# A change to a kernel

A Trainium2 kernel in raw Bass. Each change is traced through the code before it is run; then its result is given, and at the end why.

## The inputs

From the reference program:

~~~python
kernel_name = 'mk_seq_postln_d1_jaxref_r4_360aa1'
_drawn_inputs = setup_inputs
def setup_inputs(seed: int=0):
    np.random.seed(seed)
    _w = jnp.asarray
    def _L0_attn_setup():
        import math
        import jax, jax.numpy as jnp
        import numpy as np
        EPS_SUM = 1e-07
        EPS_NORM = 1e-12
        def _l2norm(x, axis):
            n = jnp.sqrt(jnp.sum(x * x, axis=axis, keepdims=True))
            return x / jnp.maximum(n, EPS_NORM)
        key = jax.random.key(seed)
        ks = jax.random.split(key, 5)
        b, N, C = (4, 1024, 256)
        x = jax.random.normal(ks[0], (b, N, C), dtype=jnp.float32)
        Wqkv = jax.random.normal(ks[1], (C, 3 * C), dtype=jnp.float32) / math.sqrt(C)
        bqkv = jax.random.normal(ks[2], (3 * C,), dtype=jnp.float32) * 0.01
        Wln = jax.random.normal(ks[3], (C, C), dtype=jnp.float32) / math.sqrt(C)
        bln = jax.random.normal(ks[4], (C,), dtype=jnp.float32) * 0.01
        return {'x': x, 'Wqkv': Wqkv, 'bqkv': bqkv, 'Wln': Wln, 'bln': bln}
    _L0_attn_in = _L0_attn_setup()
    def _L0_ffn_setup():
        import jax, jax.numpy as jnp
        import numpy as np
        B, S, D = (4, 1024, 256)
        E, H = (16, 128)
        key = jax.random.key(seed)
        k0, k1, k2, k3 = jax.random.split(key, 4)
        std = 1.0 / np.sqrt(D)
        input_tensor = jax.random.normal(k0, (B, S, D), dtype=jnp.float32)
        expert_sel = jax.random.normal(k1, (E, D), dtype=jnp.float32) * std
        keys = jax.random.normal(k2, (E, D, H), dtype=jnp.float32) * std
        values = jax.random.normal(k3, (E, H, D), dtype=jnp.float32) * (1.0 / np.sqrt(E * H))
        return {'input_tensor': input_tensor, 'expert_sel': expert_sel, 'keys': keys, 'values': values}
    _L0_ffn_in = _L0_ffn_setup()
    _d = {'L0_attn_x': _L0_attn_in['x'], 'L0_attn_Wqkv': _L0_attn_in['Wqkv'], 'L0_attn_bqkv': _L0_attn_in['bqkv'], 'L0_attn_Wln': _L0_attn_in['Wln'], 'L0_attn_bln': _L0_attn_in['bln'], 'L0_ffn_expert_sel': _L0_ffn_in['expert_sel'], 'L0_ffn_keys': _L0_ffn_in['keys'], 'L0_ffn_values': _L0_ffn_in['values']}
    _x0 = _d['L0_attn_x']
    _d['L0_attn_x'] = jax.random.normal(jax.random.fold_in(jax.random.key(seed), 1), (8, 1024, 256), dtype=_x0.dtype)
    del _x0
    return _d
def setup_inputs(seed=0):
    import zlib
    import numpy as np
    out = dict(_drawn_inputs(seed))
    spreads = {}
    factors = {'L0_attn_bln': 8.0}
    for name, (base, spread) in spreads.items():
        noise = np.random.default_rng([zlib.crc32(name.encode()), seed]).standard_normal(out[name].shape)
        drawn = base * np.exp(spread * noise) if base else spread * noise
        out[name] = jnp.asarray(drawn.astype(out[name].dtype))
    for name, factor in factors.items():
        out[name] = (out[name] * factor).astype(out[name].dtype)
    return out
~~~

## The kernel

This version passes the check below. Parts that the changes do not touch are left out, as marked.

~~~python
from contextlib import ExitStack
import concourse.bass as bass
from concourse import mybir
F32 = mybir.dt.float32
F32R = mybir.dt.float32r
ALU = mybir.AluOpType
ACT = mybir.ActivationFunctionType
AX_X = mybir.AxisListType.X
P = 128
B, N, C = 8, 1024, 256
E, H = 16, 128
M = C // P
T = N // P
GT = 4
GN = GT * P
G = T // GT
STEPS = G * E
LAG = 1
LOW = 32
EPS_SUM = 1e-7
EPS_NORM = 1e-12
EPS_LN = 1e-5
LIFT = 2.0 ** 20
WPIECES = 8
WPIECE = 2 * M * E * H // WPIECES
LOOP = dict(
    plan={
        0: [("QT", 2)], 1: [("QT", 3)], 2: [("OT", 0)], 3: [("OT", 1), ("Y", 4)],
        4: [("Y", 5)], 5: [("Y", 6), ("XT", 4)], 6: [("Y", 7), ("XT", 5)],
        7: [("XT", 6), ("QK", 0)], 8: [("XT", 7), ("QK", 1)], 9: [("GG", 0)], 10: [("QK", 2), ("GG", 1), ("LG", 1)],
        11: [("QK", 3)], 12: [("GG", 2)], 13: [("QK", 4), ("GG", 3)], 14: [("QK", 5)], 15: [("GG", 4)],
        16: [("QK", 6), ("GG", 5)], 17: [("QK", 7)], 18: [("OT", 0), ("GG", 6)],
        19: [("GG", 7), ("KS", 0)], 20: [("OT", 1)], 21: [("QT", 0), ("KV", 0)], 22: [("QT", 1)], 23: [("Y", 0)],
        24: [("Y", 1), ("XT", 0)], 25: [("Y", 2), ("XT", 1)], 26: [("Y", 3), ("XT", 2)], 27: [("XT", 3)],
        28: [("LG", 0)],
    },
    split_xT={4: 0, 8: 1},
    split_x={5: 0, 10: 1, 13: 2, 16: 3},
    bias_x={9: 0, 14: 1, 28: 2, 29: 3},
    scale_q={19: (0,), 20: (1,), 21: (2, 3), 30: (4, 5), 31: (6, 7)})
FIRST = dict(
    plan={
        7: [("QK", 0)], 8: [("QK", 1)], 9: [("QK", 2), ("GG", 0)], 10: [("QK", 3), ("GG", 1)],
        11: [("QK", 4), ("GG", 2)], 12: [("QK", 5), ("GG", 3)], 13: [("QK", 6), ("GG", 4)],
        14: [("QK", 7), ("GG", 5)], 15: [("GG", 6)], 16: [("GG", 7), ("KS", 0)], 17: [("KV", 0), ("QT", 0)],
        18: [("QT", 1)], 19: [("Y", 0)], 20: [("Y", 1), ("XT", 0)], 21: [("Y", 2), ("XT", 1)],
        22: [("Y", 3), ("XT", 2)], 23: [("XT", 3)], 24: [("LG", 0)],
    },
    split_xT={4: 0, 9: 1}, split_x={5: 0, 9: 1, 11: 2, 13: 3}, bias_x={16: 0, 17: 1, 27: 2, 28: 3},
    scale_q={16: (0, 1), 17: (2, 3), 25: (4, 5, 6, 7)})
RING_KINDS = ("QT", "Y", "XT", "LG", "OT", "KS", "KV")
FIRST_STEP = min(FIRST["split_xT"])
LAST_STEPS = 5
PIECE_STEPS = ((-1, 9), (-1, 12), (-1, 20), (-1, 22), (0, 1), (0, 3), (0, 5), (0, 7))
PIECE_LOADS = ((-1, 15), (-1, 16), (-1, 22), (-1, 23), (0, 2), (0, 3))
def batch_offset(kind, a):
    if kind in ("Y", "XT"):
        return int(a < GT)
    if kind == "QT":
        return int(a < T // 4)
    if kind == "LG":
        return 1 - a
    return 1
def schedule(it):
    return FIRST if isinstance(it, int) and it < 0 else LOOP
def stages(it, s):
    out = []
    for kind, a in schedule(it)["plan"].get(s, ()):
        if kind == "OT":
            g = 0 if s >= E else -1
            if 0 <= G * it + g < G * B:
                out.append((kind, a, g))
        elif 0 <= it + batch_offset(kind, a) < B:
            out.append((kind, a, batch_offset(kind, a)))
    return out
def ring_uses():
    return [(it, s, kind, a, off) for it in range(-1, B + 1) for s in range(STEPS)
            if not (it < 0 and s < FIRST_STEP) for kind, a, off in stages(it, s) if kind in RING_KINDS]
RING = ring_uses()
RING_AT = {u[:4]: n for n, u in enumerate(RING)}
def build_program(nc, x, xT, wqk, wvT, wln, b_qk, b_v, b_ln, esel, keys, values, ident_in, out):
    with ExitStack() as ctx:
        def sb(name, shape, dt=F32):
            return ctx.enter_context(nc.sbuf_tensor(name, shape, dt))
        def bank(name):
            return ctx.enter_context(nc.psum_tensor(name, [P, 512], F32))
        def sem(name):
            return ctx.enter_context(nc.semaphore(name))
# ... lines 89 to 97 left out
        ones = sb("ones", [P, P])
        eps_ln = sb("eps_ln", [P, 1])
        x_raw = sb("x_raw", [P, T, C])
        xT_raw = sb("xT_raw", [P, M, GN])
# ... lines 102 to 109 left out
        k_sum, k_sum_eps, k_scale = (sb(n, [P, 2]) for n in ("k_sum", "k_sum_eps", "k_scale"))
        k2_h, k2_l = sb("k2_h", [P, 2, C], F32R), sb("k2_l", [P, 2, C], F32R)
        k2_total, k4_total = sb("k2_total", [P, C]), sb("k4_total", [P, C])
        col_sums = sb("col_sums", [P, 4, 2])
        col_norm, col_scale = sb("col_norm", [P, M, 2]), sb("col_scale", [P, M, 2])
        gT_h, gT_l = k2_h, k2_l
        kvw_h, kvw_l = sb("kvw_h", [P, M, C], F32R), sb("kvw_l", [P, M, C], F32R)
        qT_h, qT_l = sb("qT_h", [P, 2, 2, M, P], F32R), sb("qT_l", [P, 2, 2, M, P], F32R)
        y = sb("y", [P, 2, C])
        y_stats, y_mv = sb("y_stats", [P, 2, 6]), sb("y_mv", [P, 2, 2])
        y_std, y_rstd = sb("y_std", [P, 2]), sb("y_rstd", [P, 2])
        kvw = y
        x1 = sb("x1", [P, T, C])
        x1T_h, x1T_l = sb("x1T_h", [P, G, M, GN], F32R), sb("x1T_l", [P, G, M, GN], F32R)
        sel = sb("sel", [E, GN])
        sel_rows = sb("sel_rows", [P, E // 4, GN])
        sel_all = sb("sel_all", [P, 2, GN])
        gated = sb("gated", [P, GN])
        gated_h, gated_l = sb("gated_h", [P, 2, GN], F32R), sb("gated_l", [P, 2, GN], F32R)
        oT = sb("oT", [P, M, GN])
        z = sb("z", [P, 2, 2, C])
        z_stats, z_mv = sb("z_stats", [P, 2, 2, 6]), sb("z_mv", [P, 2, 2, 2])
        z_std, z_rstd, z_shift = (sb(n, [P, 2, 2]) for n in ("z_std", "z_rstd", "z_shift"))
        w_stage = [oT[:].rearrange("p a n -> p (a n)"), z[:].rearrange("p a t c -> p (a t c)")]
        wqk_raw = x1[:, 0:4, :].rearrange("p (m a) c -> p m a c", m=M)
        wvT_raw, wln_raw = x1[:, 4:6, :], x1[:, 6:8, :]
        wqk_mean = sb("wqk_mean", [P, 6])
        bqk_raw = sel_all[:, 0].rearrange("p (a c) -> p a c", a=2)
        bln_raw = y[:, 1]
        bv_col = sb("bv_col", [P, M])
        bv_wide = y[:, 0].rearrange("p (m n) -> p m n", m=M)
        esel_raw = sb("esel_raw", [P, M, E])
        up_bank = [bank("up_bank0"), bank("up_bank1")]
        down_bank = [bank("down_bank0"), bank("down_bank1")]
        qk_bank, g_bank = bank("qk_bank"), bank("g_bank")
        ring_bank = [bank("ring_bank0"), bank("ring_bank1")]
        (w_qk_in, w_v_in, w_ln_in, bias_in, small_in) = map(sem, (
            "w_qk_in", "w_v_in", "w_ln_in", "bias_in", "small_in"))
        piece_in = [sem("piece_in0"), sem("piece_in1")]
        piece_hi, piece_lo = sem("piece_hi"), sem("piece_lo")
        setup_dve, means_made, setup_pe, setup_act, constants_set = map(sem, (
            "setup_dve", "means_made", "setup_pe", "setup_act", "constants_set"))
        x_in, xT_in = [sem("x_in0"), sem("x_in1")], sem("xT_in")
        xT_hi, xT_lo = sem("xT_hi"), sem("xT_lo")
        x_hi, x_lo, x_biased = map(sem, ("x_hi", "x_lo", "x_biased"))
        (qk_projected, qk_biased, q_squared, k_squared, q_fourth, k_eps, k_scaled, k_hi, k_fourth, k_lo,
         k_summed, k4_summed, g_added) = map(sem, (
             "qk_projected", "qk_biased", "q_squared", "k_squared", "q_fourth", "k_eps", "k_scaled",
             "k_hi", "k_fourth", "k_lo", "k_summed", "k4_summed", "g_added"))
        (q_lifted, q_rooted, q_floored, q_max, q_scale_set, g_hi, g_lo, cols_summed, cols_copied,
         cols_rooted, cols_inverted, kv_projected, cols_scaled) = map(sem, (
             "q_lifted", "q_rooted", "q_floored", "q_max", "q_scale_set", "g_hi", "g_lo", "cols_summed",
             "cols_copied", "cols_rooted", "cols_inverted", "kv_projected", "cols_scaled"))
        kv_summed, kv_hi, kv_lo = map(sem, ("kv_summed", "kv_hi", "kv_lo"))
        q_scaled = sem("q_scaled")
        q_transposed, qT_hi, qT_lo = map(sem, ("q_transposed", "qT_hi", "qT_lo"))
        (y_projected, y_added, y_stated, y_aggregated, y_rooted, y_inverted, x1_made, x1_transposed,
         x1T_hi, x1T_lo) = map(sem, (
             "y_projected", "y_added", "y_stated", "y_aggregated", "y_rooted", "y_inverted", "x1_made",
             "x1_transposed", "x1T_hi", "x1T_lo"))
        logits_made, logits_low, logits_summed, sel_made, rows_in = map(sem, (
            "logits_made", "logits_low", "logits_summed", "sel_made", "rows_in"))
        sel_spread, up_made, gate_applied, gated_hi, gated_lo, down_made = map(sem, (
# ... lines 173 to 179 left out
        def tile(b, t):
            return b * T + (t + 1)
        def pair(b, p):
            return b * (T // 2) + (p + 1)
        def half(b, h):
            return b * G + (h + 1)
        def out_pair(it, goff, p):
            return it * (2 * G) + (goff * 2 + p + 1)
        def at_least(eng, sm, count):
            if not isinstance(count, int) or count > 0:
                eng.wait_ge(sm, count)
        def stand_at(eng, sm, count):
            at_least(eng, sm, count)
            if not isinstance(count, int):
                eng.sem_inc(stood, 1)
        def ring_place(it, s, kind, a):
            rep = it if isinstance(it, int) else 1
            n = RING_AT[(rep, s, kind, a)]
            if n < 2:
                return ring_bank[n % 2], None, 0
            pit, ps, pkind, pa, poff = RING[n - 2]
            b = it + (pit - rep) + poff
            if pkind == "OT":
                return ring_bank[n % 2], z_added, out_pair(it + (pit - rep), poff, pa)
            read = {"QT": lambda: (qT_lo, pair(b, pa)), "Y": lambda: (y_added, tile(b, pa)),
                    "XT": lambda: (x1T_lo, tile(b, pa)), "LG": lambda: (logits_summed, half(b, pa)),
                    "KS": lambda: (cols_copied, b + 1), "KV": lambda: (kv_summed, b * M + M)}[pkind]()
            return (ring_bank[n % 2],) + read
        def ring_of(it, s, kind, a):
            rep = it if isinstance(it, int) else 1
            return ring_bank[RING_AT[(rep, s, kind, a)] % 2]
        def planned(it, s, kinds):
            return [(k, a, off) for k, a, off in stages(it if isinstance(it, int) else 1, s) if k in kinds]
        def has(it, off, lo=0):
            return not isinstance(it, int) or lo <= it + off < B
        def run(eng, step):
            for s in range(FIRST_STEP, STEPS):
                step(-1, s)
            for s in range(STEPS):
                step(0, s)
            with eng.Fori(1, B - 1) as it:
                for s in range(STEPS):
                    step(it, s)
            for s in range(STEPS):
                step(B - 1, s)
            for s in range(LAST_STEPS):
                step(B, s)
        def it_is(it, s, first):
            return isinstance(it, int) and it < 0 and s == first
        def step_exists(it, s, lag=0):
            return not isinstance(it, int) or 0 <= it * STEPS + s - lag < B * STEPS
        def step_no(it, s, lag=0):
            return it * STEPS + (s - lag)
        x_dram = x.rearrange("b (p t) c -> b p t c", t=T)
        out_dram = out.rearrange("b (p t) c -> b p t c", t=T)
        keys_flat = [keys_h[:].rearrange("p e m h -> p (e m h)"), keys_l[:].rearrange("p e m h -> p (e m h)")]
        vals_flat = [vals_h[:].rearrange("p e c -> p (e c)"), vals_l[:].rearrange("p e c -> p (e c)")]
        def piece(i, part):
            flat = (keys_flat, vals_flat)[i % 2]
            return flat[part][:, (i // 2) * WPIECE:(i // 2 + 1) * WPIECE]
        def first_group(it, g):
            return isinstance(it, int) and it == 0 and g == 0
        block = ctx.enter_context(nc.Block())
        @block.sync
        def _(sp):
            def load_half(it, h):
                at_least(sp, xT_lo, half(it + 1, h) - 1)
                sp.dma_start(xT_raw[:], xT[it + 1, :, h]).then_inc(xT_in, 16)
                at_least(sp, y_added, tile(it, GT * h + GT - 1))
                sp.dma_start(x_raw[:, GT * h:GT * h + GT],
                             x_dram[it + 1, :, GT * h:GT * h + GT]).then_inc(x_in[h], 16)
            def load_piece(i):
                src = (keys, values)[i % 2]
                sp.dma_start(w_stage[i % 2], src[:, (i // 2) * WPIECE:(i // 2 + 1) * WPIECE]
                             ).then_inc(piece_in[i % 2], 16)
            def store_pair(it, goff, p):
                at_least(sp, out_made, 2 * out_pair(it, goff, p))
                g = goff % G
                b = it + (goff - g) // G
                t = GT * g + 2 * p
                sp.dma_start(out_dram[b, :, t:t + 2], z[:, p]).then_inc(stored[p], 16)
            def move_rows(it, off, g):
                stand_at(sp, sel_made, half(it + off, g))
                at_least(sp, sel_spread, (it + off) * STEPS + g * E)
                for j in range(4):
                    sp.dma_start(sel_rows[0:P:32, j], sel[j:E:4, :]).then_inc(rows_in, 16)
# ... lines 266 to 277 left out
            def step(it, s):
                if isinstance(it, int) and (it, s) in PIECE_LOADS:
                    i = 2 + PIECE_LOADS.index((it, s))
                    sp.wait_ge(piece_lo, i - 1)
                    load_piece(i)
                if s == 0 and has(it, 1):
                    load_half(it, 0)
                if s == 7 and has(it, 1) and not (isinstance(it, int) and it < 0):
                    load_half(it, 1)
                for kind, a, off in planned(it, s, ("LG", "OT")):
                    if kind == "LG":
                        move_rows(it, off, a)
                    else:
# ... lines 291 to 295 left out
        def _(pool):
            nc.gpsimd.memset(ones[:], 1.0).then_inc(constants_set, 1)
            nc.gpsimd.memset(eps_ln[:], EPS_LN).then_inc(constants_set, 1)
            nc.gpsimd.memset(esel_h[:].bitcast(F32), 0.0).then_inc(constants_set, 1)
            nc.gpsimd.memset(esel_hl[:].bitcast(F32), 0.0).then_inc(constants_set, 1)
            def weights_lo(i):
                pool.wait_ge(piece_hi, i + 1)
                nc.gpsimd.tensor_tensor(piece(i, 1), w_stage[i % 2], piece(i, 0).bitcast(F32),
                                        ALU.subtract).then_inc(piece_lo, 1)
            for i in range(WPIECES):
                if PIECE_STEPS[i][0] < 0:
                    weights_lo(i)
            def spread_group(grp):
                pool.wait_ge(rows_in, grp * 64 + 64)
                for e in range(E):
                    stand_at(pool, gate_applied, grp * E + (e - 1))
                    i, j = divmod(e, 4)
                    nc.gpsimd.partition_broadcast(sel_all[:, e % 2], sel_rows[32 * i:32 * i + 1, j],
                                                  P).then_inc(sel_spread, 1)
                    if isinstance(grp, int) and grp == 0 and (0, e - 2) in PIECE_STEPS:
                        i = PIECE_STEPS.index((0, e - 2))
                        pool.wait_ge(sel_spread, e + 1)
                        weights_lo(i)
                        pool.wait_ge(piece_lo, i + 1)
# ... lines 320 to 324 left out
        def _(act):
            def copy(dst, src, **kw):
                return nc.scalar.activation(dst, src, ACT.Copy, **kw)
            def setup_hi():
                act.wait_ge(setup_dve, 3)
                copy(wqk_h[:], wqk_raw.rearrange("p m a c -> p m (a c)")).then_inc(setup_act, 1)
                act.wait_ge(setup_pe, 1)
                copy(wvl_h[:].rearrange("p m c -> p (m c)"), down_bank[0][:]).then_inc(setup_act, 1)
                act.wait_ge(constants_set, 4)
                act.wait_ge(small_in, 64)
                copy(esel_hl[:, :, 0:E], esel_raw[:])
                copy(esel_h[:, :, 0:E], esel_raw[:]).then_inc(setup_act, 1)
            def weights_hi(i):
                act.wait_ge(piece_in[i % 2], 16 * (i // 2 + 1))
                copy(piece(i, 0), w_stage[i % 2]).then_inc(piece_hi, 1)
            def split_hi(it, s):
                sch = schedule(it)
                if s in sch["split_xT"] and has(it, 1):
                    h = sch["split_xT"][s]
                    at_least(act, xT_in, (it + 1) * (16 * G) + 16 * (h + 1))
                    at_least(act, y_projected, tile(it, GT * h + GT - 1))
                    copy(xT_h[:, h], xT_raw[:]).then_inc(xT_hi, 1)
                if s in sch["split_x"] and has(it, 1):
                    i = sch["split_x"][s]
                    at_least(act, x_in[i // 2], (it + 1) * 16 + 16)
                    at_least(act, g_added, tile(it + 1, 2 * i - 1))
                    copy(x_h[:], x_raw[:, 2 * i:2 * i + 2]).then_inc(x_hi, 1)
            def squares(b, t):
                n = tile(b, t)
                act.wait_ge(qk_biased, n)
                at_least(act, q_transposed, pair(b - 1, t // 2))
                at_least(act, q_scale_set, b)
                nc.scalar.activation(q2[:, t], qk[:, 0:C], ACT.Square,
                                     accum_out=q_sum[:, t:t + 1]).then_inc(q_squared, 1)
                at_least(act, k_summed, n - 2)
                nc.scalar.activation(k2[:, t % 2], qk[:, C:2 * C], ACT.Square,
                                     accum_out=k_sum[:, t % 2:t % 2 + 1]).then_inc(k_squared, 1)
                act.wait_ge(q_squared, n)
                nc.scalar.activation(qk[:, 0:C], q2[:, t], ACT.Square,
                                     accum_out=q4_sum[:, t:t + 1]).then_inc(q_fourth, 1)
            def k_normalised_hi(b, t):
                n = tile(b, t)
                act.wait_ge(k_scaled, n)
                at_least(act, g_added, n - 2)
                at_least(act, kv_projected, b)
                copy(k2_h[:, t % 2], k2[:, t % 2], scale=k_scale[:, t % 2:t % 2 + 1]).then_inc(k_hi, 1)
                at_least(act, k4_summed, n - 1)
                nc.scalar.activation(k4[:], k2[:, t % 2], ACT.Square,
                                     scale=k_scale[:, t % 2:t % 2 + 1]).then_inc(k_fourth, 1)
            def early(it, s):
                for kind, t, off in planned(it, s - 1, ("QK", "KS", "LG")):
                    if kind == "LG":
                        act.wait_ge(logits_summed, half(it + off, t))
                        nc.scalar.activation(sel[:], sel[:], ACT.Sigmoid).then_inc(sel_made, 1)
                    elif kind == "QK":
                        k_normalised_hi(it + off, t)
                        if t == T - 1:
                            act.wait_ge(q_lifted, it + off + 1)
                            nc.scalar.activation(q_root[:], q4_lifted[:], ACT.Sqrt).then_inc(q_rooted, 1)
                    else:
                        act.wait_ge(cols_copied, it + off + 1)
                        nc.scalar.activation(col_norm[:], col_sums[:, 0:M], ACT.Sqrt).then_inc(cols_rooted, 1)
            def late(it, s):
                for kind, a, off in planned(it, s - 1, ("OT",)):
                    n = out_pair(it, off, a)
                    act.wait_ge(z_shift_made, n)
                    for i in range(2):
                        nc.scalar.activation(z[:, a, i], z[:, a, i], ACT.Identity, bias=z_shift[:, a, i:i + 1],
                                             scale=z_rstd[:, a, i:i + 1]).then_inc(out_made, 1)
                for kind, a, off in planned(it, s, ("QK", "GG", "KV", "QT", "Y", "XT", "LG", "OT")):
                    b = it + off
                    if kind == "QK":
                        squares(b, a)
                    elif kind == "GG" and a == T - 1:
                        act.wait_ge(g_added, tile(b, a))
                        copy(gT_h[:].rearrange("p m c -> p (m c)"), g_bank[:]).then_inc(g_hi, 1)
                    elif kind == "KV":
                        for m in range(M):
                            act.wait_ge(kv_summed, b * M + m + 1)
                            act.wait_ge(cols_scaled, b + 1)
                            at_least(act, y_projected, b * T)
                            copy(kvw_h[:, m], kvw[:, m], scale=col_scale[:, m, 0:1]).then_inc(kv_hi, 1)
                    elif kind == "QT":
                        act.wait_ge(q_transposed, pair(b, a))
                        at_least(act, y_projected, tile(b, 2 * a - 3))
                        copy(qT_h[:, a % 2].rearrange("p t m n -> p (t m n)"),
                             ring_of(it, s, kind, a)[:]).then_inc(qT_hi, 1)
                    elif kind == "Y":
                        act.wait_ge(y_aggregated, tile(b, a))
                        nc.scalar.activation(y_std[:, a % 2:a % 2 + 1], y_mv[:, a % 2, 1:2], ACT.Sqrt,
                                             bias=eps_ln[:]).then_inc(y_rooted, 1)
                    elif kind == "XT":
                        g, i = divmod(a, GT)
                        act.wait_ge(x1_transposed, tile(b, a))
                        at_least(act, up_made, (b - 1) * STEPS + (g + 1) * E)
                        copy(x1T_h[:, g, :, i * P:(i + 1) * P],
                             ring_of(it, s, kind, a)[:, 0:C].rearrange("p (m n) -> p m n", m=M)
                             ).then_inc(x1T_hi, 1)
                    elif kind == "LG":
                        act.wait_ge(logits_made, half(b, a))
                        at_least(act, rows_in, b * (64 * G) + 64 * a)
                        copy(sel[:], ring_of(it, s, kind, a)[LOW:LOW + E, :]).then_inc(logits_low, 1)
                    elif kind == "OT":
                        n = out_pair(it, off, a)
                        act.wait_ge(z_aggregated, 2 * n)
                        nc.scalar.activation(z_std[:, a], z_mv[:, a, :, 1], ACT.Sqrt,
                                             bias=eps_ln[:]).then_inc(z_rooted, 1)
            def step(it, s):
                early(it, s)
                if step_exists(it, s):
                    f = step_no(it, s)
                    act.wait_ge(gate_applied, f + 1)
                    at_least(act, down_made, f - 1)
                    copy(gated_h[:, s % 2], gated[:]).then_inc(gated_hi, 1)
                late(it, s)
                split_hi(it, s)
                if it_is(it, s, 4):
                    setup_hi()
                if isinstance(it, int) and (it, s) in PIECE_STEPS:
                    weights_hi(PIECE_STEPS.index((it, s)))
                if (s - LAG) % E == E - 1 and step_exists(it, s, LAG):
                    f = step_no(it, s, LAG)
                    grp = 2 * it + ((s - LAG) // E)
                    act.wait_ge(down_made, f + 1)
                    at_least(act, o_transposed, 2 * grp)
                    if first_group(it, (s - LAG) // E):
                        act.wait_ge(piece_lo, WPIECES)
                    for m in range(M):
                        copy(oT[:, m], down_bank[m][:]).then_inc(o_copied, 1)
            run(act, step)
        @block.vector
        def _(dve):
            V = nc.vector
            dve.wait_ge(w_qk_in, 16)
            dve.wait_ge(bias_in, 16)
            V.tensor_reduce(wqk_mean[:, 0:4], wqk_raw.rearrange("p m a c -> p (m a) c"), AX_X,
                            ALU.add).then_inc(setup_dve, 1)
            V.tensor_reduce(wqk_mean[:, 4:6], bqk_raw, AX_X, ALU.add).then_inc(setup_dve, 1)
            dve.wait_ge(setup_dve, 2)
            wqk_flat = wqk_raw.rearrange("p m a c -> p (m a) c")
            V.tensor_scalar(wqk_mean[:], wqk_mean[:], 1.0 / C, None, ALU.mult).then_inc(means_made, 1)
            dve.wait_ge(means_made, 1)
            for i in range(4):
                last = V.tensor_scalar(wqk_flat[:, i], wqk_flat[:, i], wqk_mean[:, i:i + 1], None, ALU.subtract)
            last.then_inc(setup_dve, 1)
            for a in range(2):
                last = V.tensor_scalar(qk_bias[:, a * C:(a + 1) * C], bqk_raw[:, a], wqk_mean[:, 4 + a:5 + a],
                                       None, ALU.subtract)
            last.then_inc(setup_dve, 1)
            def setup_qk():
# ... lines 475 to 477 left out
                dve.wait_ge(small_in, 64)
                dve.wait_ge(constants_set, 4)
                for m in range(M):
                    last = V.tensor_scalar(bv_wide[:, m], ones[:], bv_col[:, m:m + 1], None, ALU.mult)
# ... lines 482 to 485 left out
                                ALU.subtract).then_inc(setup_dve, 1)
            def setup_rest():
                dve.wait_ge(setup_pe, 2)
                V.tensor_copy(bvl[:], down_bank[1][:, 0:C]).then_inc(setup_dve, 1)
                dve.wait_ge(setup_dve, 8)
                V.tensor_tensor(out_bias[:], bvl[:], bln_raw, ALU.add).then_inc(setup_dve, 1)
                dve.wait_ge(setup_act, 3)
                V.tensor_tensor(esel_hl[:, :, LOW:LOW + E], esel_raw[:], esel_h[:, :, 0:E].bitcast(F32),
                                ALU.subtract).then_inc(setup_dve, 1)
                dve.wait_ge(setup_dve, 10)
            def split_lo(it, s):
                sch = schedule(it)
                if s - 1 in sch["split_xT"] and has(it, 1):
                    h = sch["split_xT"][s - 1]
                    dve.wait_ge(xT_hi, half(it + 1, h))
                    V.tensor_tensor(xT_l[:, h], xT_raw[:], xT_h[:, h].bitcast(F32),
                                    ALU.subtract).then_inc(xT_lo, 1)
                if s - 1 in sch["split_x"] and has(it, 1):
                    i = sch["split_x"][s - 1]
                    pair_x = x_raw[:, 2 * i:2 * i + 2]
                    dve.wait_ge(x_hi, pair(it + 1, i))
                    V.tensor_tensor(x_l[:], pair_x, x_h[:].bitcast(F32), ALU.subtract).then_inc(x_lo, 1)
                if s in sch["bias_x"] and has(it, 1):
                    i = sch["bias_x"][s]
                    pair_x = x_raw[:, 2 * i:2 * i + 2]
                    dve.wait_ge(x_lo, pair(it + 1, i))
                    V.tensor_tensor(pair_x, pair_x, out_bias[:].unsqueeze(1).broadcast_to((P, 2, C)),
                                    ALU.add).then_inc(x_biased, 1)
            def layer_norm(dst, src, mv, rstd):
                return V.tensor_scalar(dst, src, mv[:, 0:1], rstd, ALU.subtract, ALU.mult)
            def early(it, s):
                for kind, a, off in planned(it, s - 1, ("QK", "GG", "KS", "KV", "QT", "Y", "XT", "OT")):
                    b = it + off
                    if kind == "QK":
                        dve.wait_ge(k_squared, tile(b, a))
                        V.tensor_scalar(k_sum_eps[:, a % 2:a % 2 + 1], k_sum[:, a % 2:a % 2 + 1], EPS_SUM,
                                        None, ALU.add).then_inc(k_eps, 1)
                        dve.wait_ge(k_eps, tile(b, a))
                        V.reciprocal(k_scale[:, a % 2:a % 2 + 1],
                                     k_sum_eps[:, a % 2:a % 2 + 1]).then_inc(k_scaled, 1)
                        if a == T - 1:
                            dve.wait_ge(q_fourth, tile(b, a))
                            V.tensor_scalar(q4_lifted[:], q4_sum[:], LIFT * LIFT, 1e-30, ALU.mult,
                                            ALU.max).then_inc(q_lifted, 1)
                            V.tensor_scalar(q_floor[:], q_sum[:], EPS_SUM, EPS_NORM * LIFT, ALU.add,
                                            ALU.mult).then_inc(q_floored, 1)
                    elif kind == "GG" and a == T - 1:
                        dve.wait_ge(g_hi, b + 1)
                        V.tensor_tensor(gT_l[:].rearrange("p m c -> p (m c)"), g_bank[:],
                                        gT_h[:].bitcast(F32).rearrange("p m c -> p (m c)"),
                                        ALU.subtract).then_inc(g_lo, 1)
                    elif kind == "KS":
                        dve.wait_ge(cols_rooted, b + 1)
                        V.reciprocal(col_scale[:], col_norm[:]).then_inc(cols_inverted, 1)
                        dve.wait_ge(cols_inverted, b + 1)
                        V.tensor_scalar(col_scale[:], col_scale[:], float(N) ** -0.5, None,
                                        ALU.mult).then_inc(cols_scaled, 1)
                    elif kind == "KV":
                        for m in range(M):
                            dve.wait_ge(kv_hi, b * M + m + 1)
                            V.scalar_tensor_tensor(out=kvw_l[:, m], in0=kvw[:, m], scalar=col_scale[:, m, 0:1],
                                                   in1=kvw_h[:, m].bitcast(F32), op0=ALU.mult,
                                                   op1=ALU.subtract).then_inc(kv_lo, 1)
                    elif kind == "QT":
                        dve.wait_ge(qT_hi, pair(b, a))
                        V.tensor_tensor(qT_l[:, a % 2].rearrange("p t m n -> p (t m n)"),
# ... lines 552 to 554 left out
                    elif kind == "Y":
# ... lines 556 to 559 left out
                        layer_norm(x1[:, a], y[:, a % 2], y_mv[:, a % 2],
                                   y_rstd[:, a % 2:a % 2 + 1]).then_inc(x1_made, 1)
                    elif kind == "XT":
                        g, i = divmod(a, GT)
                        dve.wait_ge(x1T_hi, tile(b, a))
                        V.tensor_tensor(x1T_l[:, g, :, i * P:(i + 1) * P],
                                        ring_of(it, s - 1, kind, a)[:, 0:C].rearrange("p (m n) -> p m n", m=M),
                                        x1T_h[:, g, :, i * P:(i + 1) * P].bitcast(F32),
                                        ALU.subtract).then_inc(x1T_lo, 1)
                    elif kind == "OT":
                        n = out_pair(it, off, a)
                        dve.wait_ge(z_rooted, n)
# ... lines 572 to 576 left out
            def late(it, s):
                for kind, a, off in planned(it, s, ("QK",)):
                    dve.wait_ge(qk_projected, tile(it + off, a))
                    at_least(dve, q_fourth, tile(it + off, a) - 1)
                    V.tensor_tensor(qk[:], qk_bank[:], qk_bias[:], ALU.add).then_inc(qk_biased, 1)
                for kind, a, off in planned(it, s - 1, ("QK",)):
                    n = tile(it + off, a)
                    p = a % 2
# ... lines 585 to 589 left out
                        at_least(dve, cols_summed, it + off)
                        V.tensor_scalar(k2_total[:], k2[:, p], k_scale[:, p:p + 1], None,
                                        ALU.mult).then_inc(k_summed, 1)
                    else:
                        dve.wait_ge(k_summed, n - 1)
                        V.scalar_tensor_tensor(out=k2_total[:], in0=k2[:, p], scalar=k_scale[:, p:p + 1],
                                               in1=k2_total[:], op0=ALU.mult, op1=ALU.add).then_inc(k_summed, 1)
                    dve.wait_ge(k_fourth, n)
                    if a == 0:
                        V.tensor_copy(k4_total[:], k4[:]).then_inc(k4_summed, 1)
                    else:
                        dve.wait_ge(k4_summed, n - 1)
                        V.tensor_tensor(k4_total[:], k4_total[:], k4[:], ALU.add).then_inc(k4_summed, 1)
                    if a == T - 1:
                        b = it + off
                        dve.wait_ge(q_rooted, b + 1)
                        dve.wait_ge(q_floored, b + 1)
                        V.tensor_tensor(q_root[:], q_root[:], q_floor[:], ALU.max).then_inc(q_max, 1)
                        dve.wait_ge(q_max, b + 1)
                        V.reciprocal(q_scale[:], q_root[:]).then_inc(q_scale_set, 1)
                for kind, a, off in planned(it, s, ("KS", "KV", "Y", "LG", "OT")):
                    b = it + off
                    if kind == "KS":
                        dve.wait_ge(cols_summed, b + 1)
                        sums = ring_of(it, s, kind, a)
                        V.tensor_scalar(col_sums[:, 0:M].rearrange("p a b -> p (a b)"), sums[:, 0:2 * M],
                                        EPS_NORM ** 2, None, ALU.max)
                        V.tensor_copy(col_sums[:, M:2 * M].rearrange("p a b -> p (a b)"),
                                      sums[:, 2 * M:4 * M]).then_inc(cols_copied, 1)
                    elif kind == "KV":
                        dve.wait_ge(kv_projected, b + 1)
                        for m in range(M):
                            V.scalar_tensor_tensor(out=kvw[:, m], in0=bvl[:], scalar=col_sums[:, M + m, 0:1],
                                                   in1=ring_of(it, s, kind, a)[:, m * C:(m + 1) * C],
                                                   op0=ALU.mult, op1=ALU.add).then_inc(kv_summed, 1)
                    elif kind == "LG":
                        dve.wait_ge(logits_low, half(b, a))
                        V.tensor_tensor(sel[:], ring_of(it, s, kind, a)[0:E, :], sel[:],
                                        ALU.add).then_inc(logits_summed, 1)
                    elif kind == "Y":
                        n = tile(b, a)
                        dve.wait_ge(y_projected, n)
                        dve.wait_ge(x_biased, pair(b, a // 2))
                        V.tensor_tensor(y[:, a % 2], ring_of(it, s, kind, a)[:, 0:C], x_raw[:, a],
                                        ALU.add).then_inc(y_added, 1)
                        dve.wait_ge(y_added, n)
                        V.bn_stats(y_stats[:, a % 2], y[:, a % 2]).then_inc(y_stated, 1)
                        stand_at(dve, y_stated, n)
                        V.bn_aggr(y_mv[:, a % 2], y_stats[:, a % 2]).then_inc(y_aggregated, 1)
                    elif kind == "OT":
                        n = out_pair(it, off, a)
                        t = GT * (off % G) + 2 * a
                        dve.wait_ge(o_transposed, n)
                        at_least(dve, stored[a], it * (16 * G) + off * 16)
                        if isinstance(it, int) and it == 0:
                            dve.wait_ge(piece_lo, WPIECES)
                        V.tensor_tensor(z[:, a].rearrange("p t c -> p (t c)"), ring_of(it, s, kind, a)[:],
                                        x1[:, t:t + 2].rearrange("p t c -> p (t c)"),
                                        ALU.add).then_inc(z_added, 1)
                        dve.wait_ge(z_added, n)
                        for i in range(2):
                            V.bn_stats(z_stats[:, a, i], z[:, a, i]).then_inc(z_stated, 1)
                        for i in range(2):
                            stand_at(dve, z_stated, 2 * n - 1 + i)
                            V.bn_aggr(z_mv[:, a, i], z_stats[:, a, i]).then_inc(z_aggregated, 1)
                if s in schedule(it)["scale_q"] and has(it, 1):
                    for t in schedule(it)["scale_q"][s]:
                        dve.wait_ge(q_scale_set, it + 2)
                        V.tensor_scalar(q2[:, t], q2[:, t], q_scale[:, t:t + 1], LIFT, ALU.mult,
                                        ALU.mult).then_inc(q_scaled, 1)
            def step(it, s):
                early(it, s)
                if it_is(it, s, 9):
                    setup_rest()
                split_lo(it, s)
                if it_is(it, s, 5):
                    setup_qk()
                if step_exists(it, s):
# ... lines 668 to 681 left out
        def _(pe):
            mm = nc.tensor.matmul
            def product(dst, pairs, start, stop=True, **kw):
                n = 3 * len(pairs)
                i = 0
                for (lh, ll), (rh, rl) in pairs:
                    for lhs, rhs in ((lh, rh), (lh, rl), (ll, rh)):
                        last = mm(dst, lhs, rhs, start=start and i == 0, stop=stop and i == n - 1, **kw)
                        i += 1
                return last
            def both(hi, lo, *index):
                return hi[index], lo[index]
# ... lines 694 to 701 left out
            ALL = slice(None)
            def layer1(it, s):
                for kind, a, off in planned(it, s, ("QK", "GG", "KS", "KV", "QT", "Y", "XT", "LG", "OT")):
                    b = it + off
                    if kind in RING_KINDS:
                        bk, read, count = ring_place(it, s, kind, a)
                        if read is not None:
                            at_least(pe, read, count)
                    if kind == "QK":
                        h, i = divmod(a, GT)
                        pe.wait_ge(xT_lo, half(b, h))
                        at_least(pe, qk_biased, tile(b, a) - 1)
                        product(qk_bank[:], [(both(xT_h, xT_l, ALL, h, m, slice(i * P, (i + 1) * P)),
                                              both(wqk_h, wqk_l, ALL, m, ALL)) for m in range(M)],
                                start=True).then_inc(qk_projected, 1)
                    elif kind == "GG":
                        pe.wait_ge(k_lo, tile(b, a))
                        pe.wait_ge(x_lo, pair(b, a // 2))
# ... lines 720 to 727 left out
                        last.then_inc(g_added, 1)
                    elif kind == "KS":
                        pe.wait_ge(k_summed, tile(b, T - 1))
                        pe.wait_ge(k4_summed, tile(b, T - 1))
# ... lines 732 to 736 left out
                        last.then_inc(cols_summed, 1)
                    elif kind == "KV":
                        pe.wait_ge(g_lo, b + 1)
                        for c in range(M):
# ... lines 741 to 743 left out
                        last.then_inc(kv_projected, 1)
                    elif kind == "QT":
                        pe.wait_ge(q_scaled, tile(b, 2 * a + 1))
                        for i in range(2):
# ... lines 748 to 752 left out
                    elif kind == "Y":
# ... lines 754 to 756 left out
                        product(bk[:, 0:C],
# ... lines 758 to 761 left out
                                start=True).then_inc(y_projected, 1)
                    elif kind == "XT":
                        pe.wait_ge(x1_made, tile(b, a))
                        for m in range(M):
                            last = nc.tensor.transpose(bk[:, m * P:(m + 1) * P], x1[:, a, m * P:(m + 1) * P],
                                                       ident[:])
                        last.then_inc(x1_transposed, 1)
                    elif kind == "LG":
                        pe.wait_ge(x1T_lo, tile(b, GT * a + GT - 1))
                        for m in range(M):
                            mm(bk[:], esel_hl[:, m], x1T_h[:, a, m], start=(m == 0), stop=False)
                            last = mm(bk[:], esel_h[:, m], x1T_l[:, a, m], start=False, stop=(m == M - 1))
                        last.then_inc(logits_made, 1)
                    elif kind == "OT":
                        n = out_pair(it, off, a)
                        pe.wait_ge(o_copied, n - a - 1 + M)
# ... lines 778 to 783 left out
            def step(it, s):
# ... lines 785 to 795 left out
                layer1(it, s)
                if it_is(it, s, 7):
                    pe.wait_ge(setup_dve, 6)
                    for m in range(M):
                        last = mm(down_bank[1][:, 0:C], bv_wide[:, m], wln_raw[:, m], start=(m == 0),
                                  stop=(m == M - 1))
                    last.then_inc(setup_pe, 1)
                if it_is(it, s, 15):
                    pe.wait_ge(setup_dve, 10)
                if step_exists(it, s, LAG):
# ... lines 806 to 820 left out
def kernel(**inputs):
# ... lines 822 to 824 left out
    def given(name):
        return np.asarray(inputs["L0_" + name])
    def chunked(w):
        return w.reshape(-1, P, w.shape[-1]).transpose(1, 0, 2)
# ... lines 829 to 847 left out
    aps = [nc.dram_tensor("in_" + name, a.shape, mybir.dt.from_np(a.dtype), kind="ExternalInput").ap()
           for name, a in arrays.items()]
    out = nc.dram_tensor("out", (B, N, C), F32, kind="ExternalOutput").ap()
# ... lines 851 to 854 left out
~~~

## The check

Each version is built for the chip and then run in the instruction-level simulator with its race detector on. The run must end, and the outputs must be finite and agree with the reference within bounds. A version can fail by a data race, a semaphore race, a deadlock, NaN or inf, wrong values, a read of memory that it has not written, or a refusal by the build. The simulator fills memory that was never written with NaN and refuses most reads of bytes that still belong to an earlier tile.

## Change 1, to the kernel above

~~~diff
--- before.py
+++ after.py
@@ -42,17 +42,17 @@
     plan={
         7: [("QK", 0)], 8: [("QK", 1)], 9: [("QK", 2), ("GG", 0)], 10: [("QK", 3), ("GG", 1)],
         11: [("QK", 4), ("GG", 2)], 12: [("QK", 5), ("GG", 3)], 13: [("QK", 6), ("GG", 4)],
-        14: [("QK", 7), ("GG", 5)], 15: [("GG", 6)], 16: [("GG", 7), ("KS", 0)], 17: [("KV", 0), ("QT", 0)],
-        18: [("QT", 1)], 19: [("Y", 0)], 20: [("Y", 1), ("XT", 0)], 21: [("Y", 2), ("XT", 1)],
-        22: [("Y", 3), ("XT", 2)], 23: [("XT", 3)], 24: [("LG", 0)],
+        14: [("QK", 7), ("GG", 5)], 15: [("GG", 6), ("GG", 7)], 16: [("KS", 0), ("KV", 0), ("QT", 0)],
+        17: [("QT", 1)], 18: [("Y", 0)], 19: [("Y", 1), ("XT", 0)], 20: [("Y", 2), ("XT", 1)],
+        21: [("Y", 3), ("XT", 2)], 22: [("XT", 3)], 23: [("LG", 0)],
     },
-    split_xT={4: 0, 9: 1}, split_x={5: 0, 9: 1, 11: 2, 13: 3}, bias_x={16: 0, 17: 1, 27: 2, 28: 3},
-    scale_q={16: (0, 1), 17: (2, 3), 25: (4, 5, 6, 7)})
+    split_xT={4: 0, 9: 1}, split_x={5: 0, 9: 1, 11: 2, 13: 3}, bias_x={17: 0, 18: 1, 25: 2, 26: 3},
+    scale_q={15: (0, 1), 16: (2, 3), 24: (4, 5, 6, 7)})
 RING_KINDS = ("QT", "Y", "XT", "LG", "OT", "KS", "KV")
 FIRST_STEP = min(FIRST["split_xT"])
 LAST_STEPS = 5
-PIECE_STEPS = ((-1, 9), (-1, 12), (-1, 20), (-1, 22), (0, 1), (0, 3), (0, 5), (0, 7))
-PIECE_LOADS = ((-1, 15), (-1, 16), (-1, 22), (-1, 23), (0, 2), (0, 3))
+PIECE_STEPS = ((-1, 9), (-1, 12), (-1, 15), (-1, 17), (0, 1), (0, 3), (0, 5), (0, 7))
+PIECE_LOADS = ((-1, 14), (-1, 15), (-1, 17), (-1, 18), (0, 2), (0, 3))
 def batch_offset(kind, a):
     if kind in ("Y", "XT"):
         return int(a < GT)
@@ -138,6 +138,7 @@
         bln_raw = y[:, 1]
         bv_col = sb("bv_col", [P, M])
         bv_wide = y[:, 0].rearrange("p (m n) -> p m n", m=M)
+        table_ahead = sb("table_ahead", [P, 1])
         esel_raw = sb("esel_raw", [P, M, E])
         up_bank = [bank("up_bank0"), bank("up_bank1")]
         down_bank = [bank("down_bank0"), bank("down_bank1")]
@@ -210,6 +211,8 @@
             return ring_bank[RING_AT[(rep, s, kind, a)] % 2]
         def planned(it, s, kinds):
             return [(k, a, off) for k, a, off in stages(it if isinstance(it, int) else 1, s) if k in kinds]
+        def transposed_first(planned_stages):
+            return sorted(planned_stages, key=lambda stage: stage[0] != "XT")
         def has(it, off, lo=0):
             return not isinstance(it, int) or lo <= it + off < B
         def run(eng, step):
@@ -391,7 +394,8 @@
                     for i in range(2):
                         nc.scalar.activation(z[:, a, i], z[:, a, i], ACT.Identity, bias=z_shift[:, a, i:i + 1],
                                              scale=z_rstd[:, a, i:i + 1]).then_inc(out_made, 1)
-                for kind, a, off in planned(it, s, ("QK", "GG", "KV", "QT", "Y", "XT", "LG", "OT")):
+                for kind, a, off in transposed_first(
+                        planned(it, s, ("QK", "GG", "KV", "QT", "Y", "XT", "LG", "OT"))):
                     b = it + off
                     if kind == "QK":
                         squares(b, a)
@@ -438,6 +442,9 @@
                     copy(gated_h[:, s % 2], gated[:]).then_inc(gated_hi, 1)
                 late(it, s)
                 split_hi(it, s)
+                if it_is(it, s, 22):
+                    act.wait_ge(constants_set, 4)
+                    nc.scalar.activation(table_ahead[:], eps_ln[:], ACT.Sigmoid)
                 if it_is(it, s, 4):
                     setup_hi()
                 if isinstance(it, int) and (it, s) in PIECE_STEPS:
@@ -514,7 +521,8 @@
             def layer_norm(dst, src, mv, rstd):
                 return V.tensor_scalar(dst, src, mv[:, 0:1], rstd, ALU.subtract, ALU.mult)
             def early(it, s):
-                for kind, a, off in planned(it, s - 1, ("QK", "GG", "KS", "KV", "QT", "Y", "XT", "OT")):
+                for kind, a, off in transposed_first(
+                        planned(it, s - 1, ("QK", "GG", "KS", "KV", "QT", "Y", "XT", "OT"))):
                     b = it + off
                     if kind == "QK":
                         dve.wait_ge(k_squared, tile(b, a))
~~~

### Trace

1. The hunks in order.
- `FIRST["plan"]`: GG 7 moves from step 16 to 15; KS, KV and QT 0 all stand at step 16; QT 1, Y, XT and LG come one step earlier. This touches `g_bank`, `ring_bank`, `col_sums`, `kvw` and `gT_h`.
- `bias_x` becomes {17: 0, 18: 1, 25: 2, 26: 3}, and `scale_q` starts at 15. They touch `x_raw` and `q2`.
- `PIECE_STEPS` moves earlier for pieces 2 and 3, and `PIECE_LOADS` for pieces 2 to 5. They touch `w_stage`, `piece_hi` and `piece_lo`.
- `table_ahead`, [P, 1] F32, is new in SBUF.
- `transposed_first` sorts XT to the front in the Scalar engine's `late` and the Vector engine's `early`.
- A Sigmoid from `eps_ln` to `table_ahead` is added at (-1, 22).

2. Ring numbering. The first batch gives KS n=0, KV n=1, QT 0 n=2, QT 1 n=3, Y 0 n=4, Y 1 n=5, XT 0 n=6, Y 2 n=7. The order equals the old one. KS and KV have `if n < 2: return ring_bank[n % 2], None, 0`, so neither waits on a ring reader. QT 0 waits for the reader of n=0, `cols_copied` >= 1. The banks alternate as before.

3. Can GG 7 run in step 15? TensorE has `pe.wait_ge(k_lo, tile(b, a))` with tile(0,7) = 8 and `x_lo` >= 4. QK 7 stands at 14, so the Scalar engine's `early` of step 15 calls `k_normalised_hi(0, 7)`. It waits `k_scaled` >= 8, set in the Vector engine's `early` of 15, `g_added` >= 6, set by GG 5 at 14, and `k4_summed` >= 7. The lines that raise `k_lo` are left out. They lie in the gap within the Vector engine's `late` loop over `planned(it, s - 1, ("QK",))`, or thereabouts, and the old GG 7 needed the same count. `split_x` 13 gives `x_lo` = 4 at step 14. The Scalar engine then waits `g_added` >= 8 in `late` of 15 and writes `gT_h`, an alias of `k2_h` whose last TensorE read that count covers. The Vector engine writes `gT_l` in `early` of 16. No cycle arises in step 15.

4. `scale_q` at 15 waits `dve.wait_ge(q_scale_set, it + 2)`, count 1. The `T - 1` branch of the same `late` raises it earlier in program order, after `q_rooted` from the Scalar engine's `early` of 15. That closes in order, and QT 0 gets `q_scaled` >= 2 from it.

5. Step 16 on the Vector engine. `early` handles step 15's GG 7: `dve.wait_ge(g_hi, b + 1)`, met by step 3, then `g_lo` = 1. `late` handles KS: `dve.wait_ge(cols_summed, b + 1)`, met by TensorE's KS after `k_summed` and `k4_summed` reach 8 in step 15. It writes `col_sums` twice and raises `cols_copied` to 1. Next, in the same `late`, comes KV: `dve.wait_ge(kv_projected, b + 1)`, then `scalar=col_sums[:, M + m, 0:1]`.

6. What orders that read of `col_sums[:, M:]` behind the copy that wrote it? Formerly KV stood one step later, and `early` for KS came between with `dve.wait_ge(cols_rooted, b + 1)`. The Scalar engine raises that semaphore after `act.wait_ge(cols_copied, it + off + 1)`. This chain is now behind the read. The remaining wait is `kv_projected`; in the printed lines TensorE's KV waits for `g_lo` only and has no ring wait (step 2). The Trainium skill's Vector engine page says that the pipeline drain does not make a same-engine read-after-write safe, and names a [P, 1] statistic read as the next instruction's scalar as a stale case. An unordered access is therefore present. TensorE's long KV product sits between the two in time, so stale values need not appear; whether the detector stops here rests on how it treats two instructions of one engine.

7. Step 16 on the Scalar engine. The `early` call looks at step 15's plan, which holds GG only, so no KS work is done. The `late` call looks at step 16's plan and meets KV:
`act.wait_ge(kv_summed, b * M + m + 1)`, count 1, which the Vector engine's KV can give; then `act.wait_ge(cols_scaled, b + 1)`, count 1.
Who raises `cols_scaled`? Only the Vector engine's `early` branch for KS, and that looks at `s - 1`, so it runs in step 17. Its first line is `dve.wait_ge(cols_rooted, b + 1)`.

8. Who raises `cols_rooted`? The `else` branch of the Scalar engine's `early`, over `planned(it, s - 1, ("QK", "KS", "LG"))`. For KS at 16 it runs in step 17's `early`. The function `step` calls `early`, then `late`, so step 17's `early` is issued after step 16's `late`. The Scalar queue is strict FIFO in the Trainium skill's TensorE page, and a wait in its stream stops what follows.
The cycle is: Scalar step 16 `late` waits for `cols_scaled`; Vector step 17 `early` makes it but waits for `cols_rooted`; Scalar step 17 `early` makes that and stands behind the blocked wait. All these lines are printed, and no other increment of either semaphore appears.

9. Could an earlier count satisfy it? At b = 0 both semaphores are still 0, and the target is 1. `at_least` is not used here, so the wait is emitted. The old plan had KS at 16 and KV at 17, so Scalar's step 17 `early` rooted the columns before its step 17 `late` asked for the scale. In `LOOP`, KS at 19 and KV at 21 stand two steps apart. The cycle belongs to the first pass alone.

10. Remaining hunks, briefly. The `bias_x` counts hold: Y 0 at 18 needs `x_biased` >= 1 from 17, Y 2 at 20 needs 2 from 18. The sort is stable, and XT 0 before Y 1 at step 19 needs `x1_transposed` 1, which TensorE gives after `x1_made` 1 from the Vector engine's `early` of 19; TensorE's Y 1 comes first and needs nothing from the Scalar engine's Y 1. The piece loads keep `sp.wait_ge(piece_lo, i - 1)`: load 2 at 14 precedes piece 2 at 15, load 3 at 15 precedes piece 3 at 17. The Sigmoid reads `eps_ln` behind `constants_set` >= 4, with SBUF operands that ScalarE may use; `table_ahead` has no printed reader.

11. Weighing. Two faults share step 16 of the first pass. The unordered `col_sums` read comes slightly earlier in execution and would be a data race if reported on the spot. The Scalar–Vector cycle holds on every schedule and needs no judgement by a detector: the program cannot proceed past step 16. The forecast is a hang, with the race as the main rival.

Verdict before the run: it deadlocks (chance of passing: 2 in 100).

### Result

The version failed with a data race.

~~~text
RaceCondition: Single-core race (core 0)
READ(col_sums) without proper synchronization with prior op WRITE(col_sums) which is DVE instruction #79, but this READ is only synchronized with DVE instructions through #77.
Prior Instruction I-1702 : DVE TensorCopy out=[dt.float32@col_sums_set+4:[[8, 128], [1, 4]]] in=[dt.float32@ring_bank0_set+4:[[512, 128], [1, 4]]]  update:S[cols_copied]++1
Current Instruction I-1704 : DVE TensorScalarPtr wait:S[kv_projected]>=1 out=[dt.float32@y_set:[[512, 128], [1, 256]]] in=[dt.float32@bvl_set:[[256, 128], [1, 256]], dt.float32@col_sums_set+4:[[8, 128], [1, 1]], dt.float32@ring_bank1_set:[[512, 128], [1, 256]]] op0=AluOpType.mult reverse0=False op1=AluOpType.add reverse1=False apply_transpose=False is_tensor_scalar_addr=False is_scalar_tensor_tensor=True is_tensor_tensor_scan=False negate_second_output=False  update:S[kv_summed]++1
~~~

## Trying a fix

Step 6 found it: I-1704, KV's `kv_summed` producer, waits only on `kv_projected`, synchronising DVE through #77, while the `col_sums` copy I-1702 is #79. Moving KV to 17 restores the `cols_rooted` wait and also removes the cycle of steps 7 to 9.

~~~diff
--- before.py
+++ after.py
@@ -43,6 +43,6 @@
         7: [("QK", 0)], 8: [("QK", 1)], 9: [("QK", 2), ("GG", 0)], 10: [("QK", 3), ("GG", 1)],
         11: [("QK", 4), ("GG", 2)], 12: [("QK", 5), ("GG", 3)], 13: [("QK", 6), ("GG", 4)],
-        14: [("QK", 7), ("GG", 5)], 15: [("GG", 6), ("GG", 7)], 16: [("KS", 0), ("KV", 0), ("QT", 0)],
-        17: [("QT", 1)], 18: [("Y", 0)], 19: [("Y", 1), ("XT", 0)], 20: [("Y", 2), ("XT", 1)],
+        14: [("QK", 7), ("GG", 5)], 15: [("GG", 6), ("GG", 7)], 16: [("KS", 0), ("QT", 0)],
+        17: [("KV", 0), ("QT", 1)], 18: [("Y", 0)], 19: [("Y", 1), ("XT", 0)], 20: [("Y", 2), ("XT", 1)],
         21: [("Y", 3), ("XT", 2)], 22: [("XT", 3)], 23: [("LG", 0)],
     },
~~~

The Vector engine's `early` of 17 waits `cols_rooted` before KV, and its `cols_scaled` serves the Scalar engine's KV in the same step. The ring becomes KS, QT 0, KV, QT 1: KV waits `cols_copied` 1, QT 1 waits `qT_lo` 1, and Y 0 waits `kv_summed` 2, all produced in time. Y 0 stays at 18. The main remaining risk is a left-out wait or a second fault elsewhere in the change. Chance of passing: 86 in 100.

The patched version passed the check.

The run confirms that KV at step 17 clears the reported race and lets the program end with right values; it was not run on a chip. The patch cures the fault: the `cols_rooted` wait again stands before the read, and KV, now ring number 2, also waits for `cols_copied` on TensorE. It gives up only KV's move into KS's step; QT 0 stays at 16 and Y 0 at 18. No run tested the other hunks alone.

## Why change 1 failed

The deciding rule, from the Trainium skill's Vector engine page, is that issue order on that engine does not order a read after a write; for such a pair as this one, a wait or an explicit drain must cover the write. Before the change, the `early` call between the `late` calls of KS and KV supplied it through ScalarE's square root. By that page a chip may read stale data when KV's remaining wait is already met; stale values here are not run.

The trace in hindsight. Step 11 went wrong. Step 6 had found the exact pair, but closed with "whether the detector stops here rests on how it treats two instructions of one engine", and step 11 ranked the cycle first because it "holds on every schedule and needs no judgement by a detector". The missing order is just as fixed: no printed wait puts the KV read behind the copy.

The code also settles which comes first. ScalarE reaches `act.wait_ge(cols_scaled, b + 1)` only after `kv_summed`, which the racing instruction itself raises, so the race must precede the hang.

Step 6's remark about TensorE's long KV product concerns likelihood only and gives no order. The cycle of steps 7 and 8 follows from the printed code, though the failing run stopped before it; the patched version does not have it, since KV stands one step after KS again.

To carry over. When a schedule change moves a consumer closer to its producer on the same Vector or Scalar engine, list the waits that stood between them and check that a remaining wait still covers the write, directly or through another engine. If a hang also follows, ask whether the racing instruction must run before it.
